# A change to a kernel

A Trainium2 kernel in raw Bass. Each change is traced through the code before it is run; then its result is given, and at the end why.

## The inputs

From the reference program:

~~~python
kernel_name = 'mk_seq_preln_d2_jaxref_r8_fc35a2'
~~~

The reference program's inputs, by name, type and shape:

~~~text
L0_attn_x: float32 [16, 256, 256]
L0_attn_wq: float32 [256, 256]
L0_attn_wk: float32 [256, 256]
L0_attn_wv: float32 [256, 256]
L0_attn_wo: float32 [256, 256]
L0_ffn_w_gate_up: float32 [2048, 256]
L0_ffn_w_down: float32 [256, 1024]
L1_attn_Wq: float32 [256, 256]
L1_attn_bq: float32 [256]
L1_attn_Wk: float32 [256, 64]
L1_attn_bk: float32 [64]
L1_attn_Wv: float32 [256, 64]
L1_attn_bv: float32 [64]
L1_attn_Wo: float32 [64, 256]
L1_attn_bo: float32 [256]
L1_ffn_Wg: float32 [8, 256]
L1_ffn_W1: float32 [8, 176, 256]
L1_ffn_W2: float32 [8, 176, 256]
L1_ffn_W3: float32 [8, 256, 176]
~~~

## The kernel

This version passes the check below. Parts that the changes do not touch are left out, as marked.

~~~python
from contextlib import ExitStack
import numpy as np
import concourse.bass as bass
from concourse import mybir
F32 = mybir.dt.float32
F32R = mybir.dt.float32r
BF16 = mybir.dt.bfloat16
ALU = mybir.AluOpType
ACT = mybir.ActivationFunctionType
AX = mybir.AxisListType
P = 128
NSEQ, T, E = 16, 256, 256
NT = T // P
NC = E // P
# ... lines 15 to 20 left out
NB = 8
BT = 4
BN = BT * P
W0 = 3 * E
# ... lines 25 to 27 left out
def cols(start, size):
    return bass.ds(start, size)
class Names:
    pass
def live(seq):
    return not isinstance(seq, int) or 0 <= seq < NSEQ
# ... lines 34 to 53 left out
def build(nc, x_in, wqkv0, wo0, w_ff0, wq1, wkv1, bq1, bkv1, wo1, bo1, w_moe, w_gate,
          c_cos, c_sin, c_ident, c_mask, c_tri, c_sel, c_pick, out):
    ctx = ExitStack()
    with ctx:
# ... lines 58 to 62 left out
        wat_hi = sb("wat_hi", [P, NC * (W0 + E)], F32R)
        wat_lo = sb("wat_lo", [P, NC * (W0 + E)], F32R)
        wstage = sb("wstage", [P, WD_CHUNK])
        cos = sb("cos", [P, NT, HD])
        sin = sb("sin", [P, NT, HD])
        ident = sb("ident", [P, P])
        identb = sb("identb", [P, P], BF16)
        maskb = sb("maskb", [P, 4, P], BF16)
        half = sb("minus_half", [P, BT])
        bias = sb("bias_rows", [64, 2 * E], F32R)
        ones = sb("ones_rows", [64, P], F32R)
        wg_hi = sb("wg_hi", [P, NC * NEXP], F32R)
        wg_lo = sb("wg_lo", [P, NC * NEXP], F32R)
        tri = sb("tri", [P, NEXP, NEXP])
        mv = sb("mv", [P, BT, 2])
        st = sb("st", [P, BT, 6])
        rs = sb("rs", [P, 2, BT])
        nmr = sb("nmr", [P, BT])
        ps = [ctx.enter_context(nc.psum_tensor(f"bank{i}", [P, 512], F32)) for i in range(8)]
        setup = Names()
        setup.tick = ctx.enter_context(nc.semaphore("su_tick"))
        setup.x_first = ctx.enter_context(nc.semaphore("su_x_first"))
        setup.x_rest = ctx.enter_context(nc.semaphore("su_x_rest"))
        setup.w_raw = ctx.enter_context(nc.semaphore("su_w_raw"))
        setup.w_hi = ctx.enter_context(nc.semaphore("su_w_hi"))
        setup.k_ones = ctx.enter_context(nc.semaphore("su_k_ones"))
        setup.w_lo = ctx.enter_context(nc.semaphore("su_w_lo"))
        setup.const = ctx.enter_context(nc.semaphore("su_const"))
        setup.const_cp = ctx.enter_context(nc.semaphore("su_const_cp"))
        setup.raw1 = ctx.enter_context(nc.semaphore("su_raw1"))
        setup.sum1 = ctx.enter_context(nc.semaphore("su_sum1"))
        setup.hi1 = ctx.enter_context(nc.semaphore("su_hi1"))
        setup.lo1 = ctx.enter_context(nc.semaphore("su_lo1"))
        setup.wg = ctx.enter_context(nc.semaphore("su_wg"))
        phase = Names()
        phase.done = ctx.enter_context(nc.semaphore("ph_done"))
        wf = Names()
        wf.in0 = ctx.enter_context(nc.semaphore("wf_in0"))
        wf.hi0 = ctx.enter_context(nc.semaphore("wf_hi0"))
        wf.lo0 = ctx.enter_context(nc.semaphore("wf_lo0"))
        wf.in1 = ctx.enter_context(nc.semaphore("wf_in1"))
        wf.hi1 = ctx.enter_context(nc.semaphore("wf_hi1"))
        wf.lo1 = ctx.enter_context(nc.semaphore("wf_lo1"))
        dram = [nc.dram_tensor(f"scr{b}{p}", [2, 2 * P, T], F32, kind="Internal").ap() for b in range(2) for p in range(2)]
        dram_m = [nc.dram_tensor(f"scrm{p}", [16, 2, T], F32, kind="Internal").ap() for p in range(2)]
        def wqkv_at(w, layer, c, c0, n):
            base = c * W0 if layer == 0 else c * E
            return w[:, base + c0:base + c0 + n]
        def wo_at(w, layer, c):
            base = NC * W0 + c * E if layer == 0 else NC * E
# ... lines 113 to 116 left out
        def plain(eng):
            eng.sem_inc(setup.tick, 1)
        def attention(L, region, block_no):
# ... lines 120 to 126 left out
            S.xn = ctx.enter_context(nc.semaphore(f"a{L}_xn"))
# ... lines 128 to 162 left out
            S.xr = ctx.enter_context(nc.semaphore(f"a{L}_xr"))
            xn = R.xn[L]
# ... lines 165 to 169 left out
            def pe_xT(pe, s, bank):
                pe.wait_ge(S.xn, s * 2 + 2)
                for c in range(NC):
                    for j in range(NT):
                        mm = pe.transpose(ps[bank][:, c * T + j * P:c * T + (j + 1) * P],
                                          xn[:, j, c * P:(c + 1) * P], ident[:, :])
                mm.then_inc(S.xT_ps, 1)
            def pe_proj(pe, s, p, bank, c0, n, signal):
                pe.wait_ge(S.xT_lo, s + 1)
                for j in range(NT):
# ... lines 180 to 182 left out
                    for c in range(NC):
                        xs = [t[:, p, c * T + j * P:c * T + (j + 1) * P] for t in (R.xT_hi, R.xT_lo)]
                        ws = [wqkv_at(w, L, c, c0, n) for w in (wat_hi, wat_lo)]
# ... lines 186 to 194 left out
            def pe_rows(pe, s, p, u):
# ... lines 196 to 201 left out
                if not (isinstance(s, int) and U * s + u < 2):
                    pe.wait_ge(S.mx, s * U + (u - 1))
                if kind == "A":
# ... lines 205 to 207 left out
                    for i, h in enumerate(heads):
# ... lines 209 to 211 left out
                else:
# ... lines 213 to 215 left out
                    for i, h in enumerate(heads):
# ... lines 217 to 225 left out
            def pe_main(pe, s, p, u):
# ... lines 227 to 232 left out
                if not (isinstance(s, int) and U * s + u < 2):
                    pe.wait_ge(S.ex, s * U + (u - 1))
                for i, h in enumerate(heads):
                    b, sl = A.stack(h)
                    if kind == "A":
                        o, keys, queries = ps[bank][:, i * T:(i + 1) * T], slice(0, P), slice(0, T)
                    else:
                        o, keys, queries = ps[bank][:, i * P:(i + 1) * P], slice(P, T), slice(P, T)
# ... lines 241 to 245 left out
            def pe_av(pe, s, p, g):
# ... lines 247 to 250 left out
                if g % 2 == 0 and not (isinstance(s, int) and A.OE * s + g // 2 < 1):
# ... lines 252 to 261 left out
            def pe_oN(pe, s, bank, tiles):
                pe.wait_ge(S.o_sb, s * A.OE + A.OE)
                for n, j in enumerate(tiles):
# ... lines 265 to 268 left out
            def pe_oT(pe, s, bank):
                pe.wait_ge(S.on_sb, s * 2 + 2)
                plain(pe)
# ... lines 272 to 277 left out
            def pe_out(pe, s, bank):
                pe.wait_ge(S.oT_lo, s + 1)
                w, nch = min(QC, P), max(1, QC // P)
                for j in range(NT):
# ... lines 282 to 284 left out
                    for c in range(nch):
                        xs = [t[0:w, c * T + j * P:c * T + (j + 1) * P] for t in (R.oT_hi, R.oT_lo)]
                        mm = split_mm(pe, o, xs, [wo_at(t, L, c) for t in (wat_hi, wat_lo)],
                                      start=(c == 0 and L == 0), stop=(c == nch - 1))
                mm.then_inc(S.o_ps, 1)
            def pe_step0(pe, t, p):
# ... lines 291 to 317 left out
                def proj_v():
                    if live(t + 1):
                        if live(t - 2):
                            pe.wait_ge(S.xr, t - 1)
# ... lines 322 to 331 left out
                def oN():
                    if live(t - 1):
                        if live(t + 1):
                            pe.wait_ge(S.v_sb, t + 2)
                        elif live(t - 2):
                            pe.wait_ge(S.xr, t - 1)
# ... lines 338 to 361 left out
            def pe_step1(pe, t, p):
# ... lines 363 to 377 left out
                if live(t - 1):
                    if live(t - 2):
                        pe.wait_ge(S.xr, t - 1)
# ... lines 381 to 400 left out
            def act_xn(act, s):
# ... lines 402 to 406 left out
                for j in range(NT):
                    nc.scalar.activation(xn[:, j:j + 1, :], x[:, cols(2 * s + j, 1), :], ACT.Identity,
                                         bias=nmr[:, j:j + 1], scale=rs[:, 1, j:j + 1]).then_inc(S.xn, 1)
            def act_xT(act, s, p, bank):
# ... lines 411 to 413 left out
                nc.scalar.copy(R.xT_hi[:, p, :], ps[bank][:, :]).then_inc(S.xT_hi, 1)
            def act_v(act, s, p, bank):
# ... lines 416 to 418 left out
                nc.scalar.copy(R.v[:, p, :, 0:H, 0:HD], ps[bank][:, :]
                               .rearrange("p (j h d) -> p j h d", j=NT, h=H)).then_inc(S.v_sb, 1)
            def act_hold(act, s, p, bank):
# ... lines 422 to 425 left out
                nc.scalar.copy(R.hold[:, p, :].rearrange("p (j n) -> p j n", j=NT), src).then_inc(S.hold, 1)
            def act_v_from_hold(act, s, p):
# ... lines 428 to 430 left out
                nc.scalar.copy(R.v[:, p, :, 0:H, 0:HD], R.hold[:, p, :]
                               .rearrange("p (j h d) -> p j h d", j=NT, h=H)).then_inc(S.v_sb, 1)
            def act_qkT(act, s, b, bank):
# ... lines 434 to 437 left out
                nc.scalar.copy(R.split[:, b, 0, 0:n], ps[bank][:, 0:n]).then_inc(S.qkT_hi, 1)
            def act_m(act, s, bank):
                act.wait_ge(S.m_ps, s + 1)
                if live(s - 1) and L == 0:
                    act.wait_ge(S.m_out, (s - 1) * 16 + 16)
                if live(s - 1) and L == 1:
                    act.wait_ge(S.main_ps, s * U)
                nc.scalar.copy(m_rows(0), ps[bank][0:H, 0:T]).then_inc(S.m_hi, 1)
            def act_exp(act, s, p, u):
# ... lines 447 to 449 left out
                if u % 3 == 0 and not (isinstance(s, int) and NG * s + g < 2):
# ... lines 451 to 459 left out
            def act_o(act, s, e):
# ... lines 461 to 464 left out
                nc.scalar.copy(R.o[:, n * e:n * (e + 1), :], ps[4][:, 0:n * T]
                               .rearrange("p (g q) -> p g q", g=n)).then_inc(S.o_sb, 1)
            def act_oT(act, s, bank):
# ... lines 468 to 471 left out
                nc.scalar.copy(R.oT_hi[0:w, 0:n], ps[bank][0:w, 0:n]).then_inc(S.oT_hi, 1)
            def act_step0(act, t, p):
# ... lines 474 to 503 left out
                exp(3, 2)
                if live(t):
                    act_o(act, t, 0)
                if live(t + 1):
                    act_m(act, t + 1, 7)
            def act_step1(act, t, p):
                q = 1 - p
                if live(t + 2):
                    act_qkT(act, t + 2, 0, 7)
                if live(t):
                    act_exp(act, t, p, 0)
                    act_exp(act, t, p, 1)
                if live(t + 3):
                    act_xT(act, t + 3, q, 5)
                if live(t):
                    act_exp(act, t, p, 2)
                if live(t + 4):
                    act_xn(act, t + 4)
                if live(t + 3):
# ... lines 523 to 532 stand in the diff
                if L == 0:
                    if isinstance(s, int) and s < 2:
                        dve.wait_ge(setup.x_first, 16)
                    else:
                        dve.wait_ge(setup.x_rest, 16)
                if live(s - 1):
                    dve.wait_ge(S.ln_mv, s * 2)
                for j in range(NT):
                    nc.vector.bn_stats(st[:, j, :], x[:, cols(2 * s + j, 1), :].rearrange("p a e -> p (a e)"))\
                        .then_inc(S.ln_st, 1)
                dve.wait_ge(S.ln_st, s * 2 + 2)
                if live(s - 1):
                    dve.wait_ge(S.ln_rs, (s - 1) * 4 + 4)
                plain(dve)
                for j in range(NT):
                    nc.vector.bn_aggr(mv[:, j, :], st[:, j, :]).then_inc(S.ln_mv, 1)
            def v_xT(dve, s, p, bank):
                dve.wait_ge(S.xT_hi, s + 1)
                nc.vector.tensor_tensor(R.xT_lo[:, p, :], ps[bank][:, :], R.xT_hi[:, p, :].bitcast(F32),
                                        ALU.subtract).then_inc(S.xT_lo, 1)
# ... lines 553 to 573 left out
            def v_qkT(dve, s, b, bank):
                dve.wait_ge(S.qkT_hi, s * A.RB + b + 1)
                n = A.NCH * T
                nc.vector.tensor_tensor(R.split[:, b, 1, 0:n], ps[bank][:, 0:n],
                                        R.split[:, b, 0, 0:n].bitcast(F32),
                                        ALU.subtract).then_inc(S.qkT_lo, 1)
            def v_max(dve, s, p, u):
                g, kind, heads = A.unit(u)
                bank = (U * p + u) % 2
                dve.wait_ge(S.rows_ps, s * U + u + 1)
                if u == 0:
                    if live(s - 2):
                        dve.wait_ge(S.m_ps, s - 1)
                j, n = (1, 2) if kind == "A" else (0, 4)
                nc.vector.tensor_reduce(R.negm[:, p, j, heads[0]:heads[0] + n],
                                        ps[bank][:, :].rearrange("p (h k) -> p h k", h=n),
                                        axis=AX.X, op=ALU.max, negate=True).then_inc(S.mx, 1)
            def v_m(dve, s, bank):
                dve.wait_ge(S.m_hi, s + 1)
                nc.vector.tensor_tensor(m_rows(1), ps[bank][0:H, 0:T], m_rows(0).bitcast(F32),
                                        ALU.subtract).then_inc(S.m_lo, 1)
            def v_on(dve, s, bank, tiles):
                dve.wait_ge(S.oN_ps, s * (2 // len(tiles)) + tiles[0] + 1)
# ... lines 597 to 600 left out
                for n, j in enumerate(tiles):
# ... lines 602 to 604 left out
                for n, j in enumerate(tiles):
# ... lines 606 to 610 left out
            def v_oT(dve, s, bank):
                dve.wait_ge(S.oT_hi, s + 1)
                w, n = min(QC, P), max(1, QC // P) * T
                nc.vector.tensor_tensor(R.oT_lo[0:w, 0:n], ps[bank][0:w, 0:n],
                                        R.oT_hi[0:w, 0:n].bitcast(F32), ALU.subtract).then_inc(S.oT_lo, 1)
            def v_res(dve, s, bank):
                dve.wait_ge(S.o_ps, s + 1)
                xs = x[:, cols(2 * s, 2), :]
                nc.vector.tensor_tensor(xs, ps[bank][:, :].rearrange("p (j e) -> p j e", j=NT), xs,
                                        ALU.add).then_inc(S.xr, 1)
            def v_step0(dve, t, p):
                q = 1 - p
                def maximum(g, i):
                    if live(t + 1):
                        v_max(dve, t + 1, q, 3 * g + i)
# ... lines 626 to 649 left out
                maximum(3, 0)
                if live(t + 3):
                    v_xT(dve, t + 3, q, 5)
                maximum(3, 1)
                if live(t - 1):
                    v_oT(dve, t - 1, 6)
                maximum(3, 2)
                if live(t + 1):
                    v_m(dve, t + 1, 7)
            def v_step1(dve, t, p):
                q = 1 - p
                if live(t + 2):
                    v_qkT(dve, t + 2, 0, 7)
                if live(t + 4):
                    v_ln(dve, t + 4)
                if live(t + 3):
                    v_xT(dve, t + 3, q, 5)
                if live(t - 1):
                    v_on(dve, t - 1, 6, [0, 1])
# ... lines 669 to 678 stand in the diff
                    v_m(dve, t + 1, 7)
                if live(t - 1):
                    v_res(dve, t - 1, 6)
            def p_ln(pool, s):
                pool.wait_ge(S.ln_mv, s * 2 + 2)
                if live(s - 1):
                    pool.wait_ge(S.xn, (s - 1) * 2 + 2)
                plain(pool)
                nc.gpsimd.tensor_scalar(rs[:, 0, 0:NT], mv[:, 0:NT, 1], EPS, None, ALU.add).then_inc(S.ln_rs, 1)
                pool.wait_ge(S.ln_rs, s * 4 + 1)
                nc.gpsimd.tensor_tensor(rs[:, 1, 0:NT], rs[:, 0, 0:NT], half[:, 0:NT], ALU.pow).then_inc(S.ln_rs, 1)
                pool.wait_ge(S.ln_rs, s * 4 + 2)
                plain(pool)
                for j in range(NT):
                    nc.gpsimd.tensor_scalar(nmr[:, j:j + 1], mv[:, j, 0:1], rs[:, 1, j:j + 1], -1.0,
                                            ALU.mult, ALU.mult).then_inc(S.ln_rs, 1)
            def p_rope(pool, s, b):
                pool.wait_ge(S.rope_t, s * (3 * A.RB) + 3 * (b + 1))
                nc.gpsimd.tensor_tensor(R.rot[:, b, :, 0:A.RC], R.rot[:, b, :, 0:A.RC],
                                        R.rot2[:, b, :, 0:A.RC], ALU.add).then_inc(S.r_ok, 1)
            def p_causal(pool, s, p, g):
# ... lines 700 to 702 left out
                plain(pool)
# ... lines 704 to 706 left out
            def p_weights(pool, n):
                chunk = WB_CHUNK if L == 0 else WD_CHUNK
                w_in, w_hi, w_lo = (wf.in0, wf.hi0, wf.lo0) if L == 0 else (wf.in1, wf.hi1, wf.lo1)
                pool.wait_ge(w_in, n * 16 + 16)
                hi, lo = (w[:, cols(n * chunk, chunk)] for w in (wff_hi, wff_lo))
                nc.gpsimd.tensor_copy(hi, wstage[:, 0:chunk]).then_inc(w_hi, 1)
                pool.wait_ge(w_hi, n + 1)
                nc.gpsimd.tensor_tensor(lo, wstage[:, 0:chunk], hi.bitcast(F32), ALU.subtract).then_inc(w_lo, 1)
# ... lines 715 to 740 left out
            def sp_weights(sp, n):
                chunk = WB_CHUNK if L == 0 else WD_CHUNK
                src, w_in, w_lo = (w_ff0, wf.in0, wf.lo0) if L == 0 else (w_moe, wf.in1, wf.lo1)
                if live(n - 1):
                    sp.wait_ge(w_lo, n)
                sp.dma_start(wstage[:, 0:chunk], src[:, cols(n * chunk, chunk)]).then_inc(w_in, 16)
# ... lines 747 to 753 left out
            def sp_half(sp, s, hf, p):
                done = S.half1 if hf else S.half0
                for stack, srcs, lay in ((R.Q, scrq, (0, 1, 0)), (R.K, scrk, (0, 0, 1))):
# ... lines 757 to 759 left out
                    for i, r in enumerate(lay):
# ... lines 761 to 800 left out
        def first_ln(eng, engine, old, new):
# ... lines 802 to 805 left out
            if engine == "pool":
                eng.wait_ge(old["ln"].xn, old["ln_tiles"])
                new["p_ln"](eng, 0)
        def run_attention(eng, layer, engine, following, t0=None):
# ... lines 810 to 821 left out
        def feed_forward(L, region):
            R = region
            NM = (INTER0 if L == 0 else INTER1) // P
            W1 = 2 * NM * P
            moe = L == 1
# ... lines 827 to 830 left out
            S.xn = ctx.enter_context(nc.semaphore(f"f{L}_xn"))
# ... lines 832 to 837 left out
            S.hh = ctx.enter_context(nc.semaphore(f"f{L}_hh"))
# ... lines 839 to 842 left out
            S.xr = ctx.enter_context(nc.semaphore(f"f{L}_xr"))
            S.stored = ctx.enter_context(nc.semaphore(f"f{L}_stored"))
            S.sc_ps = ctx.enter_context(nc.semaphore(f"f{L}_sc_ps"))
            S.gate = ctx.enter_context(nc.semaphore(f"f{L}_gate"))
            S.tanh = ctx.enter_context(nc.semaphore(f"f{L}_tanh"))
            S.w_ok = ctx.enter_context(nc.semaphore(f"f{L}_w_ok"))
            S.wT_ps = ctx.enter_context(nc.semaphore(f"f{L}_wT_ps"))
            S.wT_hi = ctx.enter_context(nc.semaphore(f"f{L}_wT_hi"))
            S.wT_lo = ctx.enter_context(nc.semaphore(f"f{L}_wT_lo"))
            S.wb_ps = ctx.enter_context(nc.semaphore(f"f{L}_wb_ps"))
            HH = 2 if moe else 1
            def last_user(n, m, depth):
                if m >= depth:
                    return n * NM + m - depth + 1
                return n * NM + 1 - NM + max(k for k in range(NM) if k % depth == m % depth)
            def used_before(n, m, depth):
                return not isinstance(n, int) or last_user(n, m, depth) > 0
            def w_up(w, c, col):
                return w[:, c * W1 + col:c * W1 + col + P]
            def w_down(w, m):
                return w[:, NC * W1 + m * E:NC * W1 + (m + 1) * E]
            def blk_live(n):
# ... lines 865 to 871 stand in the diff
                        pe.wait_ge(S.xT_lo, n * NC)
# ... lines 873 to 878 stand in the diff
                pe.wait_ge(S.xT_lo, n * NC + NC)
                for j in range(BT):
                    o = ps[6][:, j * NEXP:(j + 1) * NEXP]
                    for c in range(NC):
                        hi, lo = (t[:, p, c, j * P:(j + 1) * P] for t in (R.xF_hi, R.xF_lo))
                        gh, gl = (w[:, c * NEXP:(c + 1) * NEXP] for w in (wg_hi, wg_lo))
                        pe.matmul(o, hi, gh, start=(c == 0), stop=False)
                        pe.matmul(o, hi, gl, start=False, stop=False)
                        mm = pe.matmul(o, lo, gh, start=False, stop=(c == NC - 1))
                mm.then_inc(S.sc_ps, 1)
            def pe_wT(pe, n):
                pe.wait_ge(S.w_ok, n + 1)
                for j in range(BT):
                    mm = pe.transpose(ps[6][0:NEXP, j * P:(j + 1) * P], R.wexp[:, j, :], ident[:, :])
                mm.then_inc(S.wT_ps, 1)
            def act_xn(act, n):
                act.wait_ge(S.ln_rs, n * (BT + 2) + BT + 2)
                if blk_live(n - 1):
                    act.wait_ge(S.xT_ps, (n - 1) * NC + NC)
                for j in range(BT):
                    nc.scalar.activation(R.xnF[:, j:j + 1, :], x[:, cols(BT * n + j, 1), :], ACT.Identity,
                                         bias=nmr[:, j:j + 1], scale=rs[:, 1, j:j + 1]).then_inc(S.xn, 1)
            def act_xT(act, n, p, c):
                act.wait_ge(S.xT_ps, n * NC + c + 1)
                if c == 0 and blk_live(n - 2):
                    act.wait_ge(S.u_ps, (n - 2) * NM + NM)
                nc.scalar.copy(R.xF_hi[:, p, c, :], ps[6][:, :]).then_inc(S.xT_hi, 1)
            def act_wT(act, n, p):
                act.wait_ge(S.wT_ps, n + 1)
                if blk_live(n - 2):
                    act.wait_ge(S.wb_ps, (n - 2) * NM + NM)
                nc.scalar.copy(R.wT[0:NEXP, p, :], ps[6][0:NEXP, :]).then_inc(S.wT_hi, 1)
            def v_ln(dve, n):
                for j in range(BT):
                    nc.vector.bn_stats(st[:, j, :], x[:, cols(BT * n + j, 1), :].rearrange("p a e -> p (a e)"))\
                        .then_inc(S.ln_st, 1)
                dve.wait_ge(S.ln_st, n * BT + BT)
                if blk_live(n - 1):
                    dve.wait_ge(S.ln_rs, (n - 1) * (BT + 2) + BT + 2)
                plain(dve)
                for j in range(BT):
                    nc.vector.bn_aggr(mv[:, j, :], st[:, j, :]).then_inc(S.ln_mv, 1)
            def v_xT(dve, n, p, c):
                dve.wait_ge(S.xT_hi, n * NC + c + 1)
                nc.vector.tensor_tensor(R.xF_lo[:, p, c, :], ps[6][:, :], R.xF_hi[:, p, c, :].bitcast(F32),
                                        ALU.subtract).then_inc(S.xT_lo, 1)
            NGATE = 9
            def v_rank(dve, n):
                dve.wait_ge(S.sc_ps, n + 1)
                sc = R.sc[:, :, :]
                nc.vector.tensor_copy(sc, ps[6][:, 0:BT * NEXP].rearrange("p (j e) -> p j e", j=BT))\
                    .then_inc(S.gate, 1)
                dve.wait_ge(S.gate, n * NGATE + 1)
                for j in range(BT):
# ... lines 933 to 938 left out
                tri_b = tri[:, :, :].rearrange("p e f -> p (e f)").rearrange("p (o n) -> p o n", o=1)\
                    .to_broadcast([P, BT, NEXP * NEXP])
# ... lines 941 to 945 left out
            def v_select(dve, n):
# ... lines 947 to 953 left out
                if blk_live(n - 1):
# ... lines 955 to 960 left out
                mid_b = R.mid[:, :].rearrange("p (j o) -> p j o", o=1).to_broadcast([P, BT, NEXP])
                nc.vector.tensor_tensor(R.tz[:, :, :], R.sc[:, :, :], mid_b, ALU.subtract).then_inc(S.gate, 1)
            def v_weights(dve, n):
                dve.wait_ge(S.tanh, n + 1)
                if blk_live(n - 1):
# ... lines 966 to 969 left out
            def act_tanh(act, n):
                act.wait_ge(S.gate, n * NGATE + NGATE)
                if blk_live(n - 1):
                    act.wait_ge(S.w_ok, n)
                nc.scalar.activation(R.th[:, :, :], R.tz[:, :, :], ACT.Tanh).then_inc(S.tanh, 1)
            def v_wT(dve, n, p):
                dve.wait_ge(S.wT_hi, n + 1)
                nc.vector.tensor_tensor(R.wT[32:32 + NEXP, p, :], ps[6][0:NEXP, :],
                                        R.wT[0:NEXP, p, :].bitcast(F32), ALU.subtract).then_inc(S.wT_lo, 1)
            def p_ln(pool, n):
                k = BT + 2
                pool.wait_ge(S.ln_mv, n * BT + BT)
                if blk_live(n - 1):
                    pool.wait_ge(S.xn, (n - 1) * BT + BT)
                plain(pool)
                nc.gpsimd.tensor_scalar(rs[:, 0, :], mv[:, :, 1], EPS, None, ALU.add).then_inc(S.ln_rs, 1)
                pool.wait_ge(S.ln_rs, n * k + 1)
                nc.gpsimd.tensor_tensor(rs[:, 1, :], rs[:, 0, :], half[:, :], ALU.pow).then_inc(S.ln_rs, 1)
                pool.wait_ge(S.ln_rs, n * k + 2)
                plain(pool)
                for j in range(BT):
                    nc.gpsimd.tensor_scalar(nmr[:, j:j + 1], mv[:, j, 0:1], rs[:, 1, j:j + 1], -1.0,
                                            ALU.mult, ALU.mult).then_inc(S.ln_rs, 1)
            def turn(p, m):
                return (p * NM + m) % 2
            def banks(p, m):
                b = 2 * turn(p, m)
                return ps[b], ps[b + 1]
# ... lines 998 to 1005 stand in the diff
                for o, off, signal in ((g_bank, 0, S.g_ps), (u_bank, NM * P, S.u_ps)):
                    for c in range(NC):
                        wh, wl = (w_up(w, c, off + m * P) for w in (wff_hi, wff_lo))
                        xh, xl = R.xF_hi[:, p, c, :], R.xF_lo[:, p, c, :]
                        pe.matmul(o[:, :], wh, xh, start=(c == 0), stop=False)
# ... lines 1011 to 1021 stand in the diff
                    act.wait_ge(S.hh, (n * NM + m - 1) * HH)
                nc.scalar.activation(R.sg[:, turn(p, m), :], banks(p, m)[0][:, :], ACT.Silu).then_inc(S.silu, 1)
            def act_hi(act, n, p, m):
                act.wait_ge(S.hh, n * (NM * HH) + HH * (m + 1))
                if used_before(n, m, 4):
                    act.wait_ge(S.dn, last_user(n, m, 4))
                nc.scalar.copy(R.h_hi[:, m % 4, :], R.hf[:, turn(p, m), :]).then_inc(S.h_hi, 1)
            def v_h(dve, n, p, m):
                dve.wait_ge(S.u_ps, n * NM + m + 1)
                dve.wait_ge(S.silu, n * NM + m + 1)
                if not (isinstance(n, int) and n * NM + m < 2):
                    dve.wait_ge(S.h_lo, (n * NM + m - 1))
                h = R.hf[:, turn(p, m), :]
                nc.vector.tensor_tensor(h, banks(p, m)[1][:, :], R.sg[:, turn(p, m), :], ALU.mult).then_inc(S.hh, 1)
                if moe:
                    dve.wait_ge(S.wb_ps, n * NM + m + 1)
                    dve.wait_ge(S.hh, n * (NM * HH) + HH * m + 1)
                    nc.vector.tensor_tensor(h, ps[7][:, :], h, ALU.mult).then_inc(S.hh, 1)
            def v_lo(dve, n, p, m):
                dve.wait_ge(S.h_hi, n * NM + m + 1)
                nc.vector.tensor_tensor(R.h_lo[:, m % 4, :], R.hf[:, turn(p, m), :], R.h_hi[:, m % 4, :].bitcast(F32),
                                        ALU.subtract).then_inc(S.h_lo, 1)
            LAG = 2
            def pe_step(pe, n, p):
# ... lines 1046 to 1051 stand in the diff
                    elif blk_live(n):
                        pe_down(pe, n, m - LAG)
                    if blk_live(n + 1) and m in (PREP, PREP + 1):
                        pe_xT(pe, n + 1, m - PREP)
                    if moe and blk_live(n + 1):
                        if m == PREP + 2:
                            pe_scores(pe, n + 1, 1 - p)
                        if m == PREP + 5:
                            pe_wT(pe, n + 1)
                    if not blk_live(n) and m == LAG - 1:
                        break
            def pe_down(pe, n, m):
                pe.wait_ge(S.h_lo, n * NM + m + 1)
                if m == 0:
                    if blk_live(n - 1):
                        pe.wait_ge(S.xr, (n - 1) * 2 + 2)
                b = m % 4
                order = [0, 2, 1, 3]
                for j in order:
# ... lines 1071 to 1075 left out
                    mm = pe.matmul(o, lo, w_down(wff_hi, m), start=False, stop=(m == NM - 1 and j % 2 == 1),
# ... lines 1077 to 1079 left out
            def act_step(act, n, p):
                if not blk_live(n):
                    return
                for m in range(NM):
                    act_silu(act, n, p, m)
                    act_hi(act, n, p, m)
                    if blk_live(n + 1):
# ... lines 1087 to 1090 left out
                        if moe and m == PREP + 4:
                            act_tanh(act, n + 1)
                        if moe and m == PREP + 5:
                            act_wT(act, n + 1, 1 - p)
            def v_step(dve, n, p):
                for m in range(NM):
                    if blk_live(n):
                        v_h(dve, n, p, m)
                        v_lo(dve, n, p, m)
                    if blk_live(n + 1) and blk_live(n):
# ... lines 1101 to 1104 left out
                        if moe and m == PREP + 2:
                            v_rank(dve, n + 1)
                        if moe and m == PREP + 3:
                            v_select(dve, n + 1)
                        if moe and m == PREP + 4:
                            v_weights(dve, n + 1)
                        if moe and m == PREP + 5:
                            v_wT(dve, n + 1, 1 - p)
                    if m == LAG - 1 and blk_live(n - 1):
                        v_res(dve, n - 1)
                    if not blk_live(n) and m == LAG - 1:
                        break
            def v_res(dve, n):
                dve.wait_ge(S.dn, n * NM + NM)
                for r in range(2):
                    xs = x[:, cols(BT * n + 2 * r, 2), :]
                    nc.vector.tensor_tensor(xs, ps[4 + r][:, :].rearrange("p (j e) -> p j e", j=2), xs,
                                            ALU.add).then_inc(S.xr, 1)
            def p_step(pool, n, p):
                if blk_live(n + 1) and blk_live(n):
# ... lines 1125 to 1135 stand in the diff
                    v_xT(eng, 0, 0, 1)
                    if moe:
                        eng.wait_ge(setup.wg, 16)
                        nc.vector.tensor_copy(R.sel[:, :, :], R.selraw[:, :, :])
                        nc.vector.memset(R.wT[:, :, :].bitcast(F32), 0.0)
                        eng.drain().then_inc(setup.wg, 1)
                        v_rank(eng, 0)
                        v_select(eng, 0)
                        v_weights(eng, 0)
                        v_wT(eng, 0, 0)
                elif engine == "act":
                    act_xn(eng, 0)
                    act_xT(eng, 0, 0, 0)
                    act_xT(eng, 0, 0, 1)
                    if moe:
                        eng.wait_ge(setup.wg, 17)
                        act_tanh(eng, 0)
                        act_wT(eng, 0, 0)
                elif engine == "pe":
                    pe_xT(eng, 0, 0)
# ... lines 1156 to 1163 stand in the diff
        def run_feed_forward(eng, F, engine, following=None, between=None):
            step = F[engine]
            F["first"](engine, eng)
            step(eng, 0, 0)
            if between:
                between(eng, 0)
            step(eng, 1, 1)
            if between:
                between(eng, 1)
            with eng.Fori(1, NB // 2 - 1) as i:
                step(eng, i * 2, 0)
                step(eng, i * 2 + 1, 1)
            if between:
                between(eng, 2)
            step(eng, NB - 2, 0)
            step(eng, NB - 1, 1)
            if following:
                first_ln(eng, engine, F, following)
            step(eng, NB, 0)
# ... lines 1183 to 1185 left out
        RA = Names()
# ... lines 1187 to 1202 left out
        RA.xn, RA.on = (RA.rot2[:, 0], RA.rot[:, 1]), RA.rot2[:, 1]
# ... lines 1204 to 1208 left out
        RF = Names()
        RF.xnF = rf("xnF", [P, BT, E])
# ... lines 1211 to 1216 left out
        RF.sel = rf("sel", [64, INTER1 // P, P], F32R)
        RF.wT = rf("wT", [64, 2, BN], F32R)
        RF.selraw = rf("selraw", [64, INTER1 // P, P])
        RF.sc = rf("sc", [P, BT, NEXP])
        RF.gt = rf("gt", [P, BT, NEXP, NEXP])
        RF.eq = rf("eq", [P, BT, NEXP, NEXP])
        RF.rank = rf("rank", [P, BT, NEXP])
        RF.halfsel = rf("halfsel", [P, BT, NEXP])
        RF.tz = rf("tz", [P, BT, NEXP])
        RF.th = rf("th", [P, BT, NEXP])
        RF.mid = rf("mid", [P, BT])
        RF.wexp = rf("wexp", [P, BT, NEXP])
# ... lines 1229 to 1231 left out
        F1 = feed_forward(1, RF)
        raw0 = RA.v[:, :, :, :, :].rearrange("p a j h d -> p (a j h d)")
        NW0 = NC * (W0 + E)
# ... lines 1235 to 1241 left out
        def prepare_layer1(dve, part):
            if part == 0:
# ... lines 1244 to 1259 left out
            elif part == 1:
                dve.wait_ge(setup.sum1, 4)
                nc.vector.tensor_copy(wat_hi[:, 0:NQ1], sum1[:, :])
                nc.vector.tensor_copy(wat_hi[0:64, NQ1:NQ1 + E], rawo[0:64, 0:E])
# ... lines 1264 to 1268 left out
            elif part == 2:
                dve.wait_ge(setup.lo1, 1)
                nc.vector.tensor_tensor(wat_lo[:, 0:NQ1], sum1[:, :], wat_hi[:, 0:NQ1].bitcast(F32), ALU.subtract)
                nc.vector.tensor_tensor(wat_lo[0:64, NQ1:NQ1 + E], rawo[0:64, 0:E],
                                        wat_hi[0:64, NQ1:NQ1 + E].bitcast(F32), ALU.subtract)
                nc.vector.tensor_tensor(wg_lo[:, :], rawg[:, 0:NC * NEXP], wg_hi[:, :].bitcast(F32), ALU.subtract)
                nc.vector.tensor_tensor(bias[32:64, :], sumb[32:64, :], bias[32:64, :].bitcast(F32), ALU.subtract)
                dve.drain().then_inc(setup.lo1, 3)
        def ones_beside_v(pool, part):
            if part < 2:
                return
            pool.wait_ge(setup.lo1, 4)
            nc.gpsimd.memset(RA.v[:, :, :, :, HD:2 * HD], 1.0)
            pool.drain().then_inc(setup.hi1, 1)
        block = ctx.enter_context(nc.Block())
        @block.sync
        def _(sp):
            x_v = x_in.rearrange("b (j p) e -> p (b j) e", p=P)
            sp.dma_start(x[:, 0:2 * NT, :], x_v[:, 0:2 * NT, :]).then_inc(setup.x_first, 16)
            for dst, src in ((cos, c_cos), (sin, c_sin)):
                sp.dma_start(dst[:, :, :], src).then_inc(setup.const, 16)
            sp.dma_start(ident[:, :], c_ident).then_inc(setup.const, 16)
            sp.dma_start(tri[:, :, :], c_tri).then_inc(setup.const, 16)
            sp.dma_start(wstage[:, 0:P], c_mask).then_inc(setup.const, 16)
            sp.dma_start(raw0[:, 0:NC * W0].rearrange("p (c n) -> p c n", c=NC),
                         wqkv0.rearrange("(c p) n -> p c n", p=P)).then_inc(setup.w_raw, 16)
            sp.dma_start(raw0[:, NC * W0:NW0].rearrange("p (c n) -> p c n", c=NC),
                         wo0.rearrange("(c p) n -> p c n", p=P)).then_inc(setup.w_raw, 16)
            sp.dma_start(x[:, 2 * NT:, :], x_v[:, 2 * NT:, :]).then_inc(setup.x_rest, 16)
            sp.wait_ge(setup.const_cp, 3)
            sp.wait_ge(setup.k_ones, 3)
            run_attention(sp, A0, "sp", F0)
            end_of_phase(sp, 1)
            sp.dma_start(rawm[:, 0:2 * E].rearrange("p (c n) -> p c n", c=NC),
                         wq1.rearrange("(c p) n -> p c n", p=P)).then_inc(setup.raw1, 16)
            sp.dma_start(rawm[:, 2 * E:2 * E + 2 * P].rearrange("p (c n) -> p c n", c=NC),
                         wkv1.rearrange("(c p) n -> p c n", p=P)).then_inc(setup.raw1, 16)
            sp.dma_start(rawo[0:64, 0:E], wo1).then_inc(setup.raw1, 16)
            sp.dma_start(rawg[:, 0:NC * NEXP].rearrange("p (c n) -> p c n", c=NC),
                         w_gate.rearrange("(c p) n -> p c n", p=P)).then_inc(setup.raw1, 16)
            sp.dma_start(pickraw, c_pick).then_inc(setup.raw1, 16)
            sp.wait_ge(setup.sum1, 2)
            for row in (0, 32):
                sp.dma_start(rawo[row:row + 1, E:2 * E], bq1).then_inc(setup.raw1, 16)
                sp.dma_start(rawo[row:row + 1, 2 * E:2 * E + P], bkv1).then_inc(setup.raw1, 16)
                sp.dma_start(rawo[row:row + 1, 3 * E:4 * E], bo1).then_inc(setup.raw1, 16)
            run_feed_forward(sp, F0, "sp", A1)
            end_of_phase(sp, 2)
            run_attention(sp, A1, "sp", F1)
# ... lines 1318 to 1324 stand in the diff
            nc.gpsimd.memset(half[:, :], -0.5).then_inc(setup.k_ones, 1)
            for n, b in enumerate((32, 96)):
                pool.wait_ge(setup.k_ones, n + 1)
# ... lines 1328 to 1334 stand in the diff
            run_attention(pool, A0, "pool", F0, t0=-2)
            end_of_phase(pool, 1)
            run_feed_forward(pool, F0, "pool", A1, ones_beside_v)
            end_of_phase(pool, 2)
            run_attention(pool, A1, "pool", F1, t0=1 - A1["ahead"])
            end_of_phase(pool, 3)
            run_feed_forward(pool, F1, "pool")
            end_of_phase(pool, 4)
# ... lines 1343 to 1350 stand in the diff
            run_feed_forward(act, F0, "act", A1)
            end_of_phase(act, 2)
            act.wait_ge(setup.hi1, 2)
            run_attention(act, A1, "act", F1)
            end_of_phase(act, 3)
            run_feed_forward(act, F1, "act")
            end_of_phase(act, 4)
        @block.vector
        def _(dve):
            dve.wait_ge(setup.const, 80)
            nc.vector.tensor_copy(identb[:, :], ident[:, :]).then_inc(setup.const_cp, 1)
            nc.vector.tensor_copy(maskb[:, :, :], wstage[:, 0:P].rearrange("p (o n) -> p o n", o=1)
# ... lines 1363 to 1371 stand in the diff
            nc.vector.memset(RA.mT.bitcast(F32), 0.0)
            dve.drain().then_inc(setup.sum1, 1)
            run_feed_forward(dve, F0, "dve", A1, prepare_layer1)
            end_of_phase(dve, 2)
            run_attention(dve, A1, "dve", F1, t0=1 - A1["ahead"])
            end_of_phase(dve, 3)
            run_feed_forward(dve, F1, "dve")
            end_of_phase(dve, 4)
        @block.tensor
# ... lines 1381 to 1387 stand in the diff
            end_of_phase(pe, 2)
            pe.wait_ge(setup.lo1, 4)
            run_attention(pe, A1, "pe", F1)
            end_of_phase(pe, 3)
            run_feed_forward(pe, F1, "pe")
            end_of_phase(pe, 4)
def constants():
    f = np.float32
    inv = (f(1.0) / np.power(f(10000.0), np.arange(0, HD, 2, dtype=f) / f(HD))).astype(f)
    ang = (np.arange(T, dtype=f)[:, None] * inv[None, :]).astype(f)
    c, s = np.cos(ang).astype(f), np.sin(ang).astype(f)
    cos = np.concatenate([c, c], 1).reshape(NT, P, HD).transpose(1, 0, 2)
    sin = np.concatenate([-s, s], 1).reshape(NT, P, HD).transpose(1, 0, 2)
    ident = np.eye(P, dtype=f)
    mask = np.where(np.arange(P)[None, :] > np.arange(P)[:, None], f(MASK), f(0.0)).astype(f)
    tri = np.broadcast_to(np.tril(np.ones((NEXP, NEXP), f), -1), (P, NEXP, NEXP))
    sel = np.zeros((64, INTER1), f)
    for e in range(NEXP):
        sel[e, e * HID:(e + 1) * HID] = 1.0
        sel[32 + e, e * HID:(e + 1) * HID] = 1.0
    sel = sel.reshape(64, INTER1 // P, P)
# ... lines 1409 to 1411 left out
    return {k: np.ascontiguousarray(v) for k, v in
            dict(c_cos=cos, c_sin=sin, c_ident=ident, c_mask=mask, c_tri=tri, c_sel=sel, c_pick=pick).items()}
def kernel(**inputs):
# ... lines 1415 to 1426 left out
    arrays = dict(
        x_in=i["L0_attn_x"],
        wqkv0=np.concatenate([i["L0_attn_wq"], i["L0_attn_wk"], i["L0_attn_wv"]], 1),
        wo0=i["L0_attn_wo"],
# ... lines 1431 to 1449 left out
~~~

## The check

Each version is built for the chip and then run in the instruction-level simulator with its race detector on. The run must end, and the outputs must be finite and agree with the reference within bounds. A version can fail by a data race, a semaphore race, a deadlock, NaN or inf, wrong values, a read of memory that it has not written, or a refusal by the build. The simulator fills memory that was never written with NaN and refuses most reads of bytes that still belong to an earlier tile.

## Change 1, to the kernel above

~~~diff
--- before.py
+++ after.py
@@ -523,10 +523,10 @@
                     act_hold(act, t + 3, q, 5)
                 if live(t - 1):
                     act_oT(act, t - 1, 6)
+                if live(t + 1):
+                    act_m(act, t + 1, 7)
                 if live(t):
                     act_o(act, t, 0)
-                if live(t + 1):
-                    act_m(act, t + 1, 7)
                 if live(t + 2):
                     act_v_from_hold(act, t + 2, p)
             def v_ln(dve, s):
@@ -669,10 +669,9 @@
                 if live(t + 1):
                     v_max(dve, t + 1, q, 0)
                     v_max(dve, t + 1, q, 1)
+                    v_max(dve, t + 1, q, 2)
                 if live(t + 3):
                     v_rope(dve, t + 3, 0, 5)
-                if live(t + 1):
-                    v_max(dve, t + 1, q, 2)
                 if live(t - 1):
                     v_oT(dve, t - 1, 6)
                 if live(t + 1):
@@ -865,7 +864,6 @@
                 return not isinstance(n, int) or 0 <= n < NB
             def pe_xT(pe, n, c):
                 if c == 0:
-                    pe.wait_ge(S.xn, n * BT + BT)
                     if blk_live(n - 1) and moe:
                         pe.wait_ge(S.wT_lo, n)
                     if blk_live(n - 1) and not moe:
@@ -873,6 +871,9 @@
                 else:
                     pe.wait_ge(S.xT_lo, n * NC + c)
                 for j in range(BT):
+                    if c == 0:
+                        pe.wait_ge(S.xn, n * BT + j + 1)
+                        plain(pe)
                     mm = pe.transpose(ps[6][:, j * P:(j + 1) * P], R.xnF[:, j, c * P:(c + 1) * P], ident[:, :])
                 mm.then_inc(S.xT_ps, 1)
             def pe_scores(pe, n, p):
@@ -998,8 +999,6 @@
             def pe_up(pe, n, p, m):
                 if m == 0:
                     pe.wait_ge(S.xT_lo, n * NC + NC)
-                    if moe:
-                        pe.wait_ge(S.wT_lo, n + 1)
                 if not (isinstance(n, int) and n * NM + m < 2):
                     pe.wait_ge(S.hh, (n * NM + m - 1) * HH)
                 g_bank, u_bank = banks(p, m)
@@ -1011,11 +1010,13 @@
                         pe.matmul(o[:, :], wh, xl, start=False, stop=False)
                         mm = pe.matmul(o[:, :], wl, xh, start=False, stop=(c == NC - 1))
                     mm.then_inc(signal, 1)
-                if moe:
-                    if not (isinstance(n, int) and n * NM + m < 1):
-                        pe.wait_ge(S.hh, (n * NM + m) * HH)
-                    pe.matmul(ps[7][:, :], R.sel[:, m, :], R.wT[:, p, :], start=True, stop=True)\
-                        .then_inc(S.wb_ps, 1)
+            def pe_w(pe, n, p, m):
+                if m == 0:
+                    pe.wait_ge(S.wT_lo, n + 1)
+                if not (isinstance(n, int) and n * NM + m < 1):
+                    pe.wait_ge(S.hh, (n * NM + m) * HH)
+                pe.matmul(ps[7][:, :], R.sel[:, m, :], R.wT[:, p, :], start=True, stop=True)\
+                    .then_inc(S.wb_ps, 1)
             def act_silu(act, n, p, m):
                 act.wait_ge(S.g_ps, n * NM + m + 1)
                 if not (isinstance(n, int) and n * NM + m < 2):
@@ -1046,6 +1047,11 @@
                 for m in range(NM):
                     if blk_live(n):
                         pe_up(pe, n, p, m)
+                        if moe and m == 0 and isinstance(n, int) and n == 0:
+                            pe_wT(pe, 0)
+                            pe.wait_ge(setup.wg, 17)
+                        if moe:
+                            pe_w(pe, n, p, m)
                     if m < LAG:
                         if blk_live(n - 1):
                             pe_down(pe, n - 1, NM - LAG + m)
@@ -1125,11 +1131,11 @@
                     p_ln(pool, n + 1)
             def sp_step(sp, n, p):
                 if moe and blk_live(n - 1):
-                    if blk_live(n - 1):
-                        sp.wait_ge(S.xr, (n - 1) * 2 + 2)
                     dst = out.rearrange("b (j p) e -> p (b j) e", p=P)
-                    sp.dma_start(dst[:, cols(BT * (n - 1), BT), :], x[:, cols(BT * (n - 1), BT), :])\
-                        .then_inc(S.stored, 16)
+                    for r in range(2):
+                        sp.wait_ge(S.xr, (n - 1) * 2 + r + 1)
+                        tiles = cols(BT * (n - 1) + 2 * r, 2)
+                        sp.dma_start(dst[:, tiles, :], x[:, tiles, :]).then_inc(S.stored, 16)
             def prep_first(engine, eng):
                 if engine == "dve":
                     v_xT(eng, 0, 0, 0)
@@ -1156,8 +1162,6 @@
                     pe_xT(eng, 0, 1)
                     if moe:
                         pe_scores(eng, 0, 0)
-                        pe_wT(eng, 0)
-                        eng.wait_ge(setup.wg, 17)
             return dict(pe=pe_step, act=act_step, dve=v_step, pool=p_step, sp=sp_step, first=prep_first,
                         ln=S, ln_tiles=NB * BT, ln_smalls=NB * (BT + 2), v_ln=v_ln, p_ln=p_ln,
                         stored=S.stored)
@@ -1318,7 +1322,7 @@
             end_of_phase(sp, 3)
             sp.dma_start(RF.selraw[:, :, :], c_sel).then_inc(setup.wg, 16)
             run_feed_forward(sp, F1, "sp")
-            sp.wait_ge(F1["stored"], 16 * NB)
+            sp.wait_ge(F1["stored"], 16 * NB * 2)
             end_of_phase(sp, 4)
         @block.gpsimd
         def _(pool):
@@ -1328,7 +1332,7 @@
                 nc.gpsimd.memset(RA.K[b:b + 32, :, :, :].bitcast(F32), 1.0).then_inc(setup.k_ones, 1)
             pool.wait_ge(setup.k_ones, 3)
             A0["pool"](pool, -3, 1)
-            pool.wait_ge(setup.w_lo, 1)
+            pool.wait_ge(setup.w_lo, 2)
             nc.gpsimd.memset(RA.v[:, :, :, :, HD:2 * HD], 1.0)
             pool.drain().then_inc(setup.hi1, 1)
             pool.wait_ge(setup.const_cp, 3)
@@ -1343,8 +1347,9 @@
         @block.scalar
         def _(act):
             A0["act"](act, -3, 1)
-            act.wait_ge(setup.w_raw, 32)
-            nc.scalar.copy(wat_hi[:, 0:NW0], raw0[:, 0:NW0]).then_inc(setup.w_hi, 1)
+            for n, part in enumerate((slice(0, NC * W0), slice(NC * W0, NW0))):
+                act.wait_ge(setup.w_raw, 16 * (n + 1))
+                nc.scalar.copy(wat_hi[:, part], raw0[:, part]).then_inc(setup.w_hi, 1)
             act.wait_ge(setup.hi1, 1)
             run_attention(act, A0, "act", F0, t0=-2)
             end_of_phase(act, 1)
@@ -1363,9 +1368,10 @@
                                   .to_broadcast([P, 4, P])).then_inc(setup.const_cp, 1)
             nc.vector.memset(ones[:, :].bitcast(F32), 1.0).then_inc(setup.const_cp, 1)
             A0["dve"](dve, -3, 1)
-            dve.wait_ge(setup.w_hi, 1)
-            nc.vector.tensor_tensor(wat_lo[:, 0:NW0], raw0[:, 0:NW0], wat_hi[:, 0:NW0].bitcast(F32),
-                                    ALU.subtract).then_inc(setup.w_lo, 1)
+            for n, part in enumerate((slice(0, NC * W0), slice(NC * W0, NW0))):
+                dve.wait_ge(setup.w_hi, n + 1)
+                nc.vector.tensor_tensor(wat_lo[:, part], raw0[:, part], wat_hi[:, part].bitcast(F32),
+                                        ALU.subtract).then_inc(setup.w_lo, 1)
             run_attention(dve, A0, "dve", F0, t0=-2)
             end_of_phase(dve, 1)
             nc.vector.memset(rawo[0:64, E:4 * E], 0.0).then_inc(setup.sum1, 1)
@@ -1381,7 +1387,7 @@
         def _(pe):
             pe.wait_ge(setup.const_cp, 3)
             A0["pe"](pe, -3, 1)
-            pe.wait_ge(setup.w_lo, 1)
+            pe.wait_ge(setup.w_lo, 2)
             run_attention(pe, A0, "pe", F0, t0=-2)
             end_of_phase(pe, 1)
             run_feed_forward(pe, F0, "pe", A1)
~~~

### Trace

1. The hunks in diff order:
 - `act_step1`: `act_m(act, t + 1, 7)` (bank 7, `S.m_hi`) moves ahead of `act_o` (bank 4, `S.o_sb`).
 - `v_step1`: the third `v_max` moves ahead of `v_rope` (`S.mx`).
 - Feed-forward `pe_xT`: one wait on `S.xn` becomes one per tile, on bank 6.
 - `pe_up` loses the `S.wT_lo` wait and the bank 7 matmul, which become `pe_w`.
 - `pe_step`: for block 0, `pe_wT` and the `setup.wg` wait follow the first `pe_up`; `prep_first` loses them.
 - `sp_step`: one store per block becomes two, and the final `stored` count doubles.
 - Setup: the layer 0 weight split becomes two parts, over `setup.w_raw`, `setup.w_hi` and `setup.w_lo`. Pool and PE now wait for `w_lo` at 2.

2. `act_m` moved. It waits on `S.m_ps` at s+1, then copies `ps[7][0:H, 0:T]` into `m_rows(0)`. Its guard for the earlier reader, `S.main_ps` in layer 1, moves with it. `act_o` keeps its own waits. The question is whether ACT can now block in `act_m` while PE needs `o_sb` before it produces `m_ps`. PE's order inside `pe_step1` is in left-out lines, so the printed code does not settle it.

3. `v_max(..., 2)` waits for `S.rows_ps` at s*U + 3 and increments `S.mx`. The three calls stay in unit order, so the counts of `S.mx` keep their meaning. It is now ahead of `v_rope`; the producer of `rows_ps` unit 2 waits for `S.mx` at s*U + 1, which unit 0 supplies. The left-out PE lines again hold the rest of any cycle. `v_oT` and the later `v_m` keep their relative order.

4. `pe_xT`. Old wait: `n * BT + BT`. New: `n * BT + j + 1` before transpose j.
 - The producer is `act_xn`, one ACT instruction per j, each with `.then_inc(S.xn, 1)`. For n=0 the values are 1, 2, 3, 4; for n=3 they are 13 to 16; for n=7, 29 to 32.
 - The question is whether count j+1 proves tile j. The Trainium skill's PSUM page says that the ScalarE queue is strict FIFO, and the only increments come from that engine, so the (j+1)th is tile j's.
 - For c=1 PE has already passed all four waits in c=0.
 - Bank 6 remains guarded: `pe.wait_ge(S.wT_lo, n)` in the moe case, for earlier blocks, stays before the first transpose, and c=1 still waits `S.xT_lo`.
 - `plain(pe)` only adds to `setup.tick`, on which no printed line waits.

5. `pe_w` and the removed wait. `pe_up` at m=0 still waits `S.xT_lo` at n*NC + NC, which covers both chunks of `R.xF_hi` and `R.xF_lo`. Its outputs are banks 0 to 3, guarded by `S.hh`. It reads nothing of `R.wT`, so that removed wait belongs to `pe_w`, and `pe_w` has it at m=0: `S.wT_lo` at n+1. Bank 7 reuse: at n=0, m=0 there is no wait; at m=1 it waits hh at 2, with HH=2, which is the second multiply of m=0, the reader of `ps[7]`. At n=1, m=0 it is 2*NM, the last reader of block 0. This closes with the same numbers that the old lines carried.

6. `pe_wT(pe, 0)` later. On PE the order is now `pe_scores(0)`, then `pe_up(0, 0, 0)`, then `pe_wT(0)`, then the `setup.wg` wait at 17, then `pe_w`.
 - Is there a cycle? DVE in `prep_first` runs `v_rank`, needing `sc_ps` 1 (already issued), then `v_select`, `v_weights`, then `v_wT`, needing `wT_hi`. ACT runs `act_tanh`, then `act_wT`, needing `wT_ps` 1. `pe_up` at n=0, m=0 needs only `xT_lo` 2, from `v_xT` earlier in DVE's list. So PE reaches `pe_wT`, which needs `w_ok` 1, and the chain ends.
 - `R.sel` is written on DVE before the drain that makes `wg` 17, and `pe_w` reads it after that wait.
 - Bank 6: `w_ok` follows `v_rank`'s read of the scores on DVE. No hole here.

7. Stores. `v_res` increments `S.xr` once per half, r=0 then r=1, on one engine. Block 0: waits 1 and 2, with tiles 0-1 and 2-3; block 7: waits 15 and 16, tiles 28-29 and 30-31. `cols(BT * n + 2 * r, 2)` in `v_res` matches. The final wait is 16*8*2 = 256, the sum of all sixteen stores, so no partial count is read.

8. The split setup, readers. `NC * W0` is 1536 columns and `NW0` is 2048; the slices 0:1536 and 1536:2048 cover the old range. DVE part 0 waits `w_hi` 1, part 1 waits 2; these are ordered ACT increments. Pool's memset of `RA.v`, which overlays `raw0`, waits `w_lo` 2, after both DVE reads. PE also waits 2. These hold.

9. The split setup, source. SP issues two DMAs back to back:
 `sp.dma_start(raw0[:, 0:NC * W0]...).then_inc(setup.w_raw, 16)`
 `sp.dma_start(raw0[:, NC * W0:NW0]...).then_inc(setup.w_raw, 16)`
 with no wait between them. The old ACT line waited for 32, the total of both. The new loop first does `act.wait_ge(setup.w_raw, 16)` and then copies columns 0:1536.
 - Can 16 be reached without the first DMA being complete? The Trainium skill's DMA page states that engines finish independently, that completion is not first-in-first-out per issuing engine, and that two DMAs in flight sharing a semaphore let a wait pass early because the later DMA's increments fill the count. It asks for one semaphore per in-flight slot.
 - Concretely: 10 increments from the `wqkv0` load and 6 from the `wo0` load make 16. ACT would then read columns of `raw0` still in flight.
 - Does another line order the two? SP's next wait is `setup.const_cp`, after both issues. ACT's preceding `A0["act"](act, -3, 1)` does not separate the two DMAs, which are already issued by SP alone.
 - So the wait at 16 can be met by different increments. The second trip, at 32, is sound.

10. Other shared DMA counts: `setup.const` is waited at 80, the total of five; `x_first` and `x_rest` are separate; `wf.in0` has SP wait `w_lo` between loads. Only the new 16 on `w_raw` is partial.

11. Weighing: steps 4 to 8 close, steps 2 and 3 rest partly on left-out lines, and step 9 is a fault in printed lines, in setup, before any main loop, and present on every schedule as an ambiguous wait. The unordered read of `raw0` is its consequence; the ambiguous semaphore is the cause that the detector should name first. The forecast is a semaphore race on `setup.w_raw`.

Verdict before the run: it fails with a semaphore race (chance of passing: 5 in 100).

### Result

The version failed with a semaphore race.

~~~text
SemaphoreRace: Activation (I-1447) waits for semaphore $103 su_w_raw >= 16, which can be met by SP (I-58) (incremented it to 16) and also by SP (I-59) (incremented it to 32): on hardware the wait may pass after either.
~~~

## Trying a fix

Step 9 found this fault: the wait of Activation I-1447 for `su_w_raw >= 16` can be met by SP I-58 or I-59, the `wqkv0` and `wo0` loads. The second load must be issued only after the first completes; a wait on SP does this without another semaphore.

~~~diff
--- before.py
+++ after.py
@@ -1297,4 +1297,5 @@
             sp.dma_start(raw0[:, 0:NC * W0].rearrange("p (c n) -> p c n", c=NC),
                          wqkv0.rearrange("(c p) n -> p c n", p=P)).then_inc(setup.w_raw, 16)
+            sp.wait_ge(setup.w_raw, 16)
             sp.dma_start(raw0[:, NC * W0:NW0].rearrange("p (c n) -> p c n", c=NC),
                          wo0.rearrange("(c p) n -> p c n", p=P)).then_inc(setup.w_raw, 16)
~~~

With the wait on SP, count 16 can come only from the `wqkv0` load, and 32 then requires both loads. The wait depends only on a DMA already issued, so it adds no cycle, and the total stays 32. The split into two parts remains. A smaller risk is a second fault in the moved `act_m` or `v_max`, whose PE counterparts lie in left-out lines; the printed store and `pe_w` counts close. Chance of passing: 85 in 100.

The patched version passed the check.

The run confirms that count 16 now has one source, in the simulator only, as the patched version was not run on a chip. The patch cures the fault but orders more than needed: the `wo0` load, and the `x_rest` load behind it, are now issued only after the `wqkv0` load has completed. "The second load must be issued only after the first completes" is false: a second semaphore would serve, on the `wo0` load and ACT's second wait.

## Why change 1 failed

A partial count on a shared semaphore proves a load only if no other load can supply it. This comes from the message and, for the chip, from the DMA page of the Trainium skill. Before the change ACT waited for 32, the total, which only both loads can reach. A chip would be exposed too: ACT could split weight columns that have not landed and pass wrong weights on; this was not run.

The trace in hindsight. The forecast before the first run was right, and step 9 decided it. The recount agrees: 2 × 768 = 1536 columns, 1536 + 512 = 2048, 32 for both loads, and 16 × 8 × 2 = 256 for the stores. Steps 2 and 3 left possible cycles open because PE's order in the layer steps is in left-out lines; the patched version keeps those moves and passed, which settles them for the simulator only. Steps 4, 5, 7 and 8 closed on printed lines; step 6 also rests on left-out ones, since the increment of `S.w_ok` is not printed. Step 10 says that only the new 16 is partial, but the waits on `setup.raw1` are in left-out lines, so the printed code does not show that. The lines that these steps trace all stand in the patched version, and no second fault showed.

To carry over. When a wait for the total of several DMAs on one semaphore is split into partial waits, check whether each partial count can come only from the load whose bytes are read next; if it cannot, give each load its own semaphore, issue the second after a wait for the first, or keep the wait for the total.
